# Multi-wavelength attention with layer norms and a routed mixture-of-experts feed-forward block

A Trainium2 kernel in raw Bass, and a series of changes to it. Each change is traced through the code, then its result is given.

Each engine runs its own program, and semaphores carry every dependency between engines; Pool first adds START to a list of them. Setup writes queries, keys and values to DRAM scratch, after which a flag selects either a pipelined attention path over 64 heads or a general path. The pipelined path also finishes the feed-forward part of the first 24 row tiles, so the closing phase handles `TAIL` groups of four tiles there and `NG` groups on the general path. In that closing phase the sync engine loads `w1_sb` and `w2_sb` into `ring` and each group's `xg` and `ag` into `scores`. The tensor, scalar and vector engines then pass each group through projection, layer norm, routing, experts and a final layer norm into `yo`, which the sync engine stores.

## The inputs

The reference program's inputs, by name, type and shape:

~~~text
L0_attn_x: float32 [4, 1024, 128]
L0_attn_Wq: float32 [128, 128]
L0_attn_bq: float32 [128]
L0_attn_Wk: float32 [128, 128]
L0_attn_bk: float32 [128]
L0_attn_Wv: float32 [128, 128]
L0_attn_bv: float32 [128]
L0_attn_Wo: float32 [128, 128]
L0_attn_bo: float32 [128]
L0_attn_phase_modulators: float32 [16, 16]
L0_attn_interference_weights: float32 [16]
L0_ffn_router_w: float32 [128, 9]
L0_ffn_router_b: float32 [9]
L0_ffn_w1: float32 [8, 128, 512]
L0_ffn_w2: float32 [8, 512, 128]
~~~

## The kernel

This version passes the check below. Parts that the changes do not touch are left out, as marked.

~~~python
from contextlib import ExitStack
import numpy as np
import concourse.bass as bass
from concourse import mybir
FP32 = mybir.dt.float32
I32 = mybir.dt.int32
ALU = mybir.AluOpType
ACT = mybir.ActivationFunctionType
AX = mybir.AxisListType
P = 128
B, S, E = 4, 1024, 128
H, D, W = 16, 8, 16
NE, F, NR = 8, 512, 9
KT = S // P
HALF = 512
NH = B * H
VC = 32
G = 4
QG = S // G
NCH = 2 * W
CK = KT // 2
SLOTS = 4
GT = 4
NG = B * S // (GT * P)
FC = F // P
TAIL = KT // GT
PAIRS = NH // 2
FIRST_PAIR = H // 2
SCALE = 1.0 / np.sqrt(D)
KERR = 2.7e-18 * 1000000.0
EPS = 1e-5
SAFE_SCORE = 9000.0
SAFE_PRODUCT = SAFE_SCORE / (SCALE * D)
MAGIC = 1.5 * 2.0 ** 23
TWO_PI = (6.28125, 0.0019352436065673828, 6.357301884918343e-08)
PI = 3.1415925
RSQRT_SEED = float(0x5F3759DF)
# ... lines 38 to 40 left out
VSTEPS = 10
START = 1
SP_FULLS, SP_FREES = KT + 2, KT + 1
def build(nc, x, wq, bq, wk, bk, wv, bv, wo, bo, pm, iw, rw, rb, w1, w2, out):
    qt_dram = nc.dram_tensor("qt_scratch", (B, P, S), FP32, kind="Internal").ap()
    kt_dram = nc.dram_tensor("kt_scratch", (B, P, S), FP32, kind="Internal").ap()
    v_dram = nc.dram_tensor("v_scratch", (B, P, KT, E), FP32, kind="Internal").ap()
    att_dram = nc.dram_tensor("att_scratch", (B * S // P, P, E), FP32, kind="Internal").ap()
    x_tiles = x.rearrange("b (t p) e -> (b t) p e", p=P)
    out_tiles = out.rearrange("b (t p) e -> (b t) p e", p=P)
    ctx = ExitStack()
    with ctx:
        def sb(name, shape, dt=FP32):
            return ctx.enter_context(nc.sbuf_tensor(name, shape, dt))
        def ps(name, shape):
            return ctx.enter_context(nc.psum_tensor(name, shape, FP32))
        def sem(name):
            return ctx.enter_context(nc.semaphore(name))
# ... lines 59 to 104 left out
        def apart(engine):
            engine.nop(nofuse=True)
# ... lines 107 to 119 left out
        CONST_DMAS = 12
        def sync_setup(sp):
            def everywhere(ap, n):
                return ap.rearrange("(o n) -> o n", o=1).to_broadcast([P, n])
# ... lines 124 to 130 left out
            for dst, src in loads:
                sp.dma_start(dst, src).then_inc(consts_loaded, 16)
            with sp.Fori(0, B) as b:
                sp.wait_ge(xT_ready, b + START)
                sp.dma_start(xa, x_tiles[bass.ds(b * KT, KT)].rearrange("t p e -> p t e")).then_inc(x_loaded, 16)
                sp.wait_ge(q_made, b + 1 + START)
                sp.dma_start(qt_dram[bass.ds(b, 1)].rearrange("o p s -> p (o s)"), qt[:, :]).then_inc(qkv_stored, 16)
# ... lines 138 to 141 left out
        def pool_setup(pool):
            for started in (xT_ready, q_made, k_made, v_mm, v_made, peak_made, qkv_stored, probs_ready, tr_full,
                            tr_read, att_made, att_stored, gen_scores, gen_tr, ff_x1, ff_gelu, ff_expert,
                            ff_added, ff_stored, tile_x1_made, tile_products, tile_out_free):
                pool.sem_inc(started, START)
            nc.gpsimd.memset(ident[:, :], 1.0)
# ... lines 148 to 160 left out
        def scalar_setup(act):
# ... lines 162 to 164 left out
            act.preload_act_table(ACT.Exp)
            with act.Fori(0, B) as b:
                act.wait_ge(q_mm, b + 1)
                act.wait_ge(qkv_stored, 48 * b + START)
# ... lines 169 to 172 left out
        def tensor_setup(pe):
            pe.wait_ge(consts_made, 1)
            pe.wait_ge(consts_loaded, 16 * CONST_DMAS)
            with pe.Fori(0, B) as b:
                pe.wait_ge(x_loaded, 16 * (b + 1))
                pe.wait_ge(k_made, b + START)
# ... lines 179 to 201 left out
        def vector_setup(dve):
# ... lines 203 to 224 left out
            nc.vector.tensor_scalar(wl_weight[:, :], wl_weight[:, :], 1.0 / W, None, ALU.mult)
            with dve.Fori(0, B) as b:
                dve.wait_ge(xT_ready, b + 1 + START)
                dve.wait_ge(v_mm, b + START)
# ... lines 229 to 251 left out
        def stepper(dve, signal, base, counted):
            def then(ins):
                ins.then_inc(signal, 1)
                counted[0] += 1
                dve.wait_ge(signal, base + counted[0])
            return then
        def over_tiles(row, nt):
            n = row.shape[1]
            return row[:, :].rearrange("p (o n) -> p o n", o=1).to_broadcast([P, nt, n])
        def wide(a, nt):
            return a.rearrange("p (t o) -> p t o", o=1).to_broadcast([P, nt, NR])
        def norm_views(a, nt):
            cols = [a[:, i * nt:(i + 1) * nt] for i in range(8, 11)]
            return (a[:, 0:6 * nt].rearrange("p (t s) -> p t s", s=6), a[:, 6 * nt:8 * nt].rearrange("p (t s) -> p t s", s=2), *cols)
        def route_views(a, nt):
            return [a[:, i * NR * nt:(i + 1) * NR * nt].rearrange("p (t r) -> p t r", r=NR) for i in range(7)]
        def layer_norm(then, src, dst, nt, views, dve):
            stats, mv, var_, y_, t_ = views
            src, dst = (a.rearrange("p (t e) -> p t e", e=E) for a in (src, dst))
            for t in range(nt):
                last = nc.vector.bn_stats(stats[:, t, :], src[:, t, :])
            then(last)
            apart(dve)
            for t in range(nt):
                last = nc.vector.bn_aggr(mv[:, t, :], stats[:, t, :])
            then(last)
            then(nc.vector.tensor_scalar(var_, mv[:, :, 1], EPS, None, ALU.add))
            then(nc.vector.tensor_scalar(y_.bitcast(I32), var_.bitcast(I32), -0.5, RSQRT_SEED, ALU.mult, ALU.add))
            for _ in range(4):
                then(nc.vector.tensor_tensor(t_, y_, y_, ALU.mult))
                then(nc.vector.scalar_tensor_tensor(t_, t_, -0.5, var_, ALU.mult, ALU.mult))
                then(nc.vector.scalar_tensor_tensor(y_, t_, 1.5, y_, ALU.add, ALU.mult))
            for t in range(nt):
                last = nc.vector.tensor_scalar(dst[:, t, :], src[:, t, :], mv[:, t, 0:1], y_[:, t:t + 1], ALU.subtract, ALU.mult)
            return last
# ... lines 287 to 289 left out
            def pick(dst, src):
                then(nc.vector.tensor_reduce(m4, src, axis=AX.X, op=ALU.max))
                then(nc.vector.tensor_tensor(eq, src, wide(m4, nt), ALU.is_equal))
                then(nc.vector.tensor_tensor(eq, eq, over_tiles(rank, nt), ALU.mult))
                then(nc.vector.tensor_reduce(m4, eq, axis=AX.X, op=ALU.max))
                then(nc.vector.tensor_tensor(dst, eq, wide(m4, nt), ALU.is_equal))
# ... lines 296 to 309 left out
        def load_qk(sp, b):
            sp.dma_start(qt[:, :], qt_dram[bass.ds(b, 1)].rearrange("o p s -> p (o s)")).then_inc(qk_loaded, 16)
            sp.dma_start(kt_[:, :], kt_dram[bass.ds(b, 1)].rearrange("o p s -> p (o s)")).then_inc(qk_loaded, 16)
        def load_v(sp, b):
            sp.dma_start(vv[:, :, :], v_dram[bass.ds(b, 1)].rearrange("o p t e -> p (o t) e")).then_inc(v_loaded, 16)
        def store_att(sp, b):
            for qh in range(2):
                sp.dma_start(att_dram[bass.ds(b * KT + 4 * qh, 4)].rearrange("q p e -> p q e"),
                             att[:, :, :].rearrange("p (qb qh) e -> p qh qb e", qh=2)[:, qh]).then_inc(att_stored, 16)
        km_ready = sem("km_ready")
# ... lines 320 to 338 left out
        def sync_main(sp):
            load_qk(sp, 0)
            load_v(sp, 0)
            with sp.Fori(1, B) as b:
                sp.wait_ge(sc_full, SP_FULLS * H * b)
                load_qk(sp, b)
# ... lines 345 to 349 left out
                apart(sp)
                with sp.Fori(0, KT) as t:
                    i = (b - 1) * KT + t
                    sp.wait_ge(tile_x1_made, i + START)
                    sp.dma_start(tile_x[:, :], x_tiles[bass.ds(i, 1)].rearrange("o p e -> p (o e)")).then_inc(tile_in, 16)
                    sp.dma_start(tile_att[:, :], att_dram[bass.ds(i, 1)].rearrange("o p e -> p (o e)")).then_inc(tile_in, 16)
                    sp.wait_ge(tile_products, i + START)
                    sp.dma_start(tile_w[:, :], w1.rearrange("d e f -> d (e f)")).then_inc(tile_w1, 16)
# ... lines 358 to 361 left out
        def copy_values(pool, n, buf):
            pool.wait_ge(v_loaded, 16 * (n // H + 1))
            pool.wait_ge(slot_free, NCH * (n - 1) + SLOTS)
            nc.gpsimd.tensor_copy(vh[:, buf, :, 0:D], vv[:, :, bass.ds((n % H) * D, D)]).then_inc(vh_ready, 1)
        def pool_main(pool):
# ... lines 367 to 369 left out
            nc.gpsimd.tensor_copy(vh[:, 1, :, 0:D], vv[:, :, D:2 * D]).then_inc(vh_ready, 1)
            with pool.Fori(1, FIRST_PAIR) as i:
                copy_values(pool, 2 * i, 0)
                copy_values(pool, 2 * i + 1, 1)
            with pool.Fori(0, PAIRS - FIRST_PAIR) as i:
                copy_values(pool, 2 * (i + FIRST_PAIR), 0)
                copy_values(pool, 2 * (i + FIRST_PAIR) + 1, 1)
                pool.wait_ge(tile_done, i + 1)
                pool.dma_start(out_tiles[bass.ds(i, 1)].rearrange("o p e -> p (o e)"), tile_out[:, :]).then_inc(tile_stored, 16)
                pool.wait_ge(tile_stored, 16 * (i + 1))
                pool.sem_inc(tile_out_free, 1)
        def scalar_main(act):
            act.preload_act_table(ACT.Exp)
            scale_bits = scales[0:1, :].bitcast(I32)
            scale = [act.alloc_register(f"scale_{w2}") for w2 in range(2)]
            def quads(n, first, last):
                with act.Fori(first, last) as quad:
                    for i in range(8):
                        pair, half, w2 = i // 4, (i // 2) % 2, i % 2
# ... lines 389 to 396 left out
                        nc.scalar.activation(ring[:, i % SLOTS, 0:cols],
                                             scores[:, bass.ds(n % 2, 1), half * CK:(half + 1) * CK, :].rearrange("p o k s -> p (o k s)")[:, 0:cols],
                                             ACT.Exp, scale=scale[w2]).then_inc(probs_ready, 1)
            with act.Fori(0, H) as n:
                quads(n, 0, 4)
            with act.Fori(0, PAIRS - FIRST_PAIR) as i:
                n = 2 * (i + FIRST_PAIR)
                quads(n, 0, 3)
# ... lines 405 to 411 left out
                quads(n + 1, 1, 4)
        def score_tile(pe, m, k, first=False):
            if k == 0:
                pe.wait_ge(km_ready, m + 1)
                if not first:
                    pe.wait_ge(sc_free, SP_FREES * m)
            elif k == 1:
                if not first:
                    pe.wait_ge(diff_ready, KT * m)
            else:
# ... lines 422 to 426 left out
        def transpose_colmax(pe, m, tile_no=None):
            pe.wait_ge(colmax_ready, m + 1)
            if tile_no is not None:
                pe.wait_ge(tile_hidden_copied, 4 * tile_no + 3)
            for t in range(KT):
                last = nc.tensor.transpose(sc[:, 0, t * P:(t + 1) * P], colmax[:, t * P:(t + 1) * P], ident[:, :])
            last.then_inc(sc_full, 1)
        def broadcast_rowmax(pe, m, slot_read=None):
            pe.wait_ge(sc_free, SP_FREES * (m + 1))
            if slot_read is not None:
                pe.wait_ge(*slot_read)
            for t in range(KT):
                last = nc.tensor.matmul(sc[:, 1, t * P:(t + 1) * P], rowmax[:, t:t + 1].to_broadcast([P, P]),
                                        ident[:, :], start=True, stop=True)
            last.then_inc(sc_full, 1)
# ... lines 442 to 456 left out
        def transpose_numer(pe, n, quad):
            pe.wait_ge(tr_read, 4 * n + quad + START)
            for pair in range(2):
                pe.wait_ge(pv_read, 8 * n + 2 * quad + pair + 1)
                for blk in range(4):
                    last = nc.tensor.transpose(tr[:, pair, blk * P:(blk + 1) * P],
                                               numer[:, pair, blk * P:(blk + 1) * P], ident[:, :])
            last.then_inc(tr_full, 1)
        def tile_attention(pe, i, n):
            pe.wait_ge(tile_in, 32 * (i + 1))
            pe.wait_ge(tr_read, 4 * n + 1 + START)
            nc.tensor.transpose(tr[:, 0, 0:P], tile_att[:, :], ident[:, :]).then_inc(tile_attT_ready, 1)
        def tile_projection(pe, i):
            pe.wait_ge(tile_attT_made, i + 1)
            nc.tensor.matmul(tr[:, 1, 0:E], tile_attT[:, :], wo_sb[:, :], start=True, stop=True).then_inc(tile_y, 1)
        def tile_transpose(pe, i):
            pe.wait_ge(tile_x1_made, i + 1 + START)
            nc.tensor.transpose(tr[:, 0, 0:P], tile_x1[:, :], ident[:, :]).then_inc(tile_x1T_ready, 1)
        def tile_router(pe, i):
            pe.wait_ge(tile_x1T_made, i + 1)
            nc.tensor.matmul(tr[:, 1, 0:NR], tile_x1T[:, :], rw_sb[:, :], start=True, stop=True).then_inc(tile_logits, 1)
        def tile_slice(pe, i, m, k):
            if k == 0:
                pe.wait_ge(tile_w1, 16 * (i + 1))
                pe.wait_ge(sc_free, SP_FREES * m + KT)
            elif k >= 2:
                pe.wait_ge(tile_hidden_copied, 4 * i + k - 1)
            for j in range(2 * FC):
                col = (2 * FC * k + j) * P
                last = nc.tensor.matmul(sc[:, k % 2, j * P:(j + 1) * P], tile_w[:, col:col + P], tile_x1T[:, :], start=True, stop=True)
            last.then_inc(tile_hidden, 1)
# ... lines 488 to 502 left out
        def head_products(pe, n, nxt, tile_no=None, part=0):
            buf = 1 if part == 2 else 0
            for quad in range(4):
                for wi in range(4):
# ... lines 507 to 515 left out
                    if nxt is not None:
                        if quad < 2:
                            score_tile(pe, nxt, 4 * quad + wi)
                        elif quad == 3 and wi == 0:
                            transpose_colmax(pe, nxt, tile_no if part == 1 else None)
                        elif quad == 3 and wi == 1:
                            broadcast_rowmax(pe, nxt, [None, (tile_hidden_copied, 4 * tile_no + 4), (tile_added, tile_no + 1)][part]
                                             if tile_no is not None else None)
                    if tile_no is not None and part == 1:
                        if quad == 1 and wi:
                            if wi == 1:
                                tile_attention(pe, tile_no, n)
                            elif wi == 2:
                                tile_projection(pe, tile_no)
                            else:
                                tile_transpose(pe, tile_no)
                        elif quad == 2:
                            tile_slice(pe, tile_no, nxt, wi)
                    if tile_no is not None and part == 2 and quad == 2:
                        tile_part_two(pe, tile_no, nxt, wi)
            transpose_numer(pe, n, 3)
        def tensor_main(pe):
            pe.wait_ge(qk_loaded, 32)
            for k in range(KT):
                score_tile(pe, 0, k, first=True)
            transpose_colmax(pe, 0)
            broadcast_rowmax(pe, 0)
            with pe.Fori(0, FIRST_PAIR) as i:
                head_products(pe, 2 * i, 2 * i + 1, part=1)
                head_products(pe, 2 * i + 1, 2 * i + 2, part=2)
            with pe.Fori(0, PAIRS - FIRST_PAIR - 1) as i:
                n = 2 * (i + FIRST_PAIR)
                head_products(pe, n, n + 1, i, 1)
                head_products(pe, n + 1, n + 2, i, 2)
            head_products(pe, NH - 2, NH - 1, PAIRS - FIRST_PAIR - 1, 1)
            head_products(pe, NH - 1, None, PAIRS - FIRST_PAIR - 1, 2)
        def mask_keys(dve, m, first=False):
            if not first:
                dve.wait_ge(sc_full, SP_FULLS * m - 1)
            dve.wait_ge(qk_loaded, 32 * (m // H + 1) if not first else 32)
            nc.vector.tensor_scalar(km[:, :], kt_[:, :], headmask[:, bass.ds(m % H, 1)], None, ALU.mult).then_inc(km_ready, 1)
        def copy_scores(dve, m, k):
            dve.wait_ge(sc_full, SP_FULLS * m + k + 1)
            nc.vector.tensor_copy(scores[:, bass.ds(m % 2, 1), k, :].rearrange("p o s -> p (o s)"), sc[:, k % 2, :]).then_inc(sc_free, 1)
        def column_max(dve, m, r):
            dve.wait_ge(sc_free, SP_FREES * m + KT)
            apart(dve)
            last = nc.vector.tensor_reduce(colmax[:, r * QG:(r + 1) * QG],
                                           scores[:, bass.ds(m % 2, 1), :, r * QG:(r + 1) * QG].rearrange("p o k q -> p (o q) k"),
                                           axis=AX.X, op=ALU.max)
            if r == G - 1:
                last.then_inc(colmax_ready, 1)
        def row_max(dve, m):
            dve.wait_ge(sc_full, SP_FULLS * m + KT + 1)
            nc.vector.tensor_reduce(rowmax[:, :], sc[:, 0, :].rearrange("p (t k) -> p t k", k=P), axis=AX.X,
                                    op=ALU.max).then_inc(sc_free, 1)
        def subtract_max(dve, m, k):
            if k == 0:
                dve.wait_ge(sc_full, SP_FULLS * (m + 1))
            tile_ = scores[:, bass.ds(m % 2, 1), k, :].rearrange("p o s -> p (o s)")
            nc.vector.tensor_tensor(tile_, tile_, sc[:, 1, :], ALU.subtract).then_inc(diff_ready, 1)
        def exponentials(dve, m, pair, first=False):
            base = VSTEPS * (8 * m + pair)
            y = scores[:, bass.ds(m % 2, 1), KT - 1, HALF:S].rearrange("p o s -> p (o s)")
            rest, power, probs = vrest[:, :], vpower[:, :], vprobs[:, pair % 2, :]
            then = stepper(dve, vexp_step, base, [0])
            dve.wait_ge(diff_ready, KT * (m + 1))
            if not first:
                dve.wait_ge(vexp_step, base)
            apart(dve)
            then(nc.vector.tensor_scalar(rest, y, scales_log2[:, bass.ds((2 * pair + 1) * H + m % H, 1)], EXP2_LOW, ALU.mult, ALU.max))
            then(nc.vector.tensor_scalar(power, rest, MAGIC, None, ALU.add))
            then(nc.vector.scalar_tensor_tensor(rest, power, -MAGIC, rest, ALU.add, ALU.subtract))
            then(nc.vector.tensor_scalar(power.bitcast(I32), power, -(MAGIC - 127.0), 2.0 ** 23, ALU.add, ALU.mult))
            then(nc.vector.tensor_scalar(probs, rest, -EXP2[4], EXP2[3], ALU.mult, ALU.add))
            then(nc.vector.tensor_tensor(probs, probs, rest, ALU.mult))
            for coefficient in (-EXP2[2], EXP2[1], -EXP2[0]):
                then(nc.vector.scalar_tensor_tensor(probs, probs, coefficient, rest, ALU.add, ALU.mult))
            nc.vector.scalar_tensor_tensor(probs, probs, 1.0, power, ALU.add, ALU.mult).then_inc(vexp_step, 1)
        def copy_numer(dve, n, quad, pair):
            dve.wait_ge(slot_free, SLOTS + NCH * n + 8 * quad + 4 * (pair + 1))
            dve.wait_ge(tr_full, 4 * n + quad + START)
            nc.vector.tensor_copy(numer[:, pair, :], pv[:, pair, :]).then_inc(pv_read, 1)
        def normalise(dve, n, quad):
            dve.wait_ge(tr_full, 4 * n + quad + 1 + START)
            blocks = tr[:, :, :].rearrange("p a (m c) -> p (a m) c", c=VC)
            nc.vector.reciprocal(recip[:, :], blocks[:, :, D]).then_inc(norm_step, 1)
            dve.wait_ge(norm_step, 8 * n + 2 * quad + 1)
            nc.vector.tensor_tensor(coef[:, :], recip[:, :],
                                    wl_wide[:, 2 * quad:2 * quad + 2, :, :].rearrange("p a t w -> p (a t w)"),
                                    ALU.mult).then_inc(norm_step, 1)
            dve.wait_ge(norm_step, 8 * n + 2 * quad + 2)
            nc.vector.tensor_tensor(parts[:, 2 * quad:2 * quad + 2, :, :, :].rearrange("p a t w d -> p (a t w) d"), blocks[:, :, 0:D],
                                    coef[:, :].rearrange("p (g o) -> p g o", o=1).to_broadcast([P, 32, D]),
                                    ALU.mult).then_inc(tr_read, 1)
        def sum_wavelengths(dve, n):
            dve.wait_ge(tr_read, 4 * (n + 1) + START)
            dve.wait_ge(att_stored, 32 * (n // H) + START)
            nc.vector.tensor_reduce(att[:, :, bass.ds((n % H) * D, D)], parts[:, :, :, :, :].rearrange("p a t w d -> p t d a w"),
                                    axis=AX.XY, op=ALU.add).then_inc(att_made, 1)
        def tile_part_one_vector(dve, i, step, then):
            if step == 0:
                dve.wait_ge(tile_in, 32 * (i + 1))
                dve.wait_ge(tile_attT_ready, i + 1)
                nc.vector.tensor_copy(tile_attT[:, :], tr[:, 0, 0:P]).then_inc(tile_attT_made, 1)
                then(nc.vector.tensor_tensor(tile_z[:, :], tile_x[:, :], bo_sb[:, :], ALU.add))
            elif step == 1:
                dve.wait_ge(tile_y, i + 1)
                then(nc.vector.tensor_tensor(tile_z[:, :], tile_z[:, :], tr[:, 1, 0:E], ALU.add))
                layer_norm(then, tile_z[:, :], tile_x1[:, :], 1, t_norm, dve).then_inc(tile_x1_made, 1)
            elif step == 2:
                dve.wait_ge(tile_x1T_ready, i + 1)
                nc.vector.tensor_copy(tile_x1T[:, :], tr[:, 0, 0:P]).then_inc(tile_x1T_made, 1)
            elif step == 3:
                dve.wait_ge(tile_logits, i + 1)
                then(nc.vector.tensor_tensor(t_lg, tr[:, 1, 0:NR].rearrange("p (t r) -> p t r", r=NR), over_tiles(rb_sb, 1), ALU.add))
                then(nc.vector.tensor_reduce(t_four[0], t_lg, axis=AX.X, op=ALU.max))
                nc.vector.tensor_tensor(t_lg, t_lg, wide(t_four[0], 1), ALU.subtract).then_inc(tile_logits_made, 1)
        def copy_hidden(dve, i, k):
            dve.wait_ge(tile_hidden, 4 * i + k + 1)
            if k == 0:
                dve.wait_ge(tile_products, i + START)
            nc.vector.tensor_copy(tile_h[:, k * S:(k + 1) * S], sc[:, k % 2, :]).then_inc(tile_hidden_copied, 1)
        def tile_gates(dve, i, then):
            dve.wait_ge(tile_exp, i + 1)
            route(then, t_route, t_four, 1)
            then(nc.vector.scalar_tensor_tensor(tile_z[:, :], tile_x1[:, :], t_route[6][:, 0, NE:NE + 1], tile_x1[:, :], ALU.mult, ALU.add))
        def tile_finish(dve, i, then):
            dve.wait_ge(tile_products, i + 1 + START)
            for e in range(NE - 1):
                then(nc.vector.scalar_tensor_tensor(tile_z[:, :], sc[:, 1, e * P:(e + 1) * P], t_route[6][:, 0, e:e + 1],
                                                    tile_z[:, :], ALU.mult, ALU.add))
            e = NE - 1
            nc.vector.scalar_tensor_tensor(tile_z[:, :], sc[:, 1, e * P:(e + 1) * P], t_route[6][:, 0, e:e + 1],
                                           tile_z[:, :], ALU.mult, ALU.add).then_inc(tile_added, 1)
            dve.wait_ge(tile_added, i + 1)
            dve.wait_ge(tile_out_free, i + START)
            layer_norm(then, tile_z[:, :], tile_out[:, :], 1, t_norm, dve).then_inc(tile_done, 1)
        def vector_head(dve, n, nxt, i=None, part=0, then=None, keys_for=None):
            shares = {0: 1, 1: 2, 3: 3, 5: 4, 8 if part == 1 else 7: 5, 9: 6, 13 if part else 11: 7}
            if nxt is not None:
                dve.wait_ge(probs_ready, NCH * n + START)
            for quad in range(4):
                for wi in range(4):
                    if quad == 2 and wi == 0 and part == 1:
                        tile_part_one_vector(dve, i, 3, then)
                    if wi == 0 and quad:
                        normalise(dve, n, quad - 1)
                    if wi % 2 == 1:
                        copy_numer(dve, n, quad, wi // 2)
                    if nxt is not None:
                        if quad < 2:
                            copy_scores(dve, nxt, 4 * quad + wi)
                        elif quad == 2:
                            column_max(dve, nxt, wi)
                        elif wi == 0:
                            row_max(dve, nxt)
                        elif wi < 3:
                            for k in range(4 * (wi - 1), 4 * wi):
                                subtract_max(dve, nxt, k)
                            if wi == 2 and keys_for is not None:
                                mask_keys(dve, keys_for)
                    if quad == 1 and wi and part == 1:
                        tile_part_one_vector(dve, i, wi - 1, then)
                    if quad == 2 and part == 1:
                        copy_hidden(dve, i, wi)
# ... lines 682 to 686 left out
                    if at in shares:
                        exponentials(dve, n, shares[at])
                    elif nxt is not None and at == 15:
                        exponentials(dve, nxt, 0)
            normalise(dve, n, 3)
            sum_wavelengths(dve, n)
        def vector_main(dve):
            mask_keys(dve, 0, first=True)
            for k in range(KT):
                copy_scores(dve, 0, k)
# ... lines 697 to 701 left out
            mask_keys(dve, 1)
            exponentials(dve, 0, 0, first=True)
            with dve.Fori(0, H) as n:
                vector_head(dve, n, n + 1, keys_for=n + 2)
            def pair(i, last):
                n = 2 * (i + FIRST_PAIR)
                counted = [0]
                then = stepper(dve, tile_step, TILE_STEPS * i, counted)
                vector_head(dve, n, n + 1, i, 1, then, keys_for=None if last else n + 2)
                vector_head(dve, n + 1, None if last else n + 2, i, 2, then, keys_for=None if last else n + 3)
                assert counted[0] == TILE_STEPS, counted
            with dve.Fori(0, PAIRS - FIRST_PAIR - 1) as i:
                pair(i, False)
            pair(PAIRS - FIRST_PAIR - 1, True)
        TILE_STEPS = 60
# ... lines 717 to 727 left out
        GEN_STEPS = 11
        def sync_general(sp):
            with sp.Fori(0, B) as b:
                sp.wait_ge(att_made, H * KT * b + START)
                load_qk(sp, b)
                load_v(sp, b)
                sp.wait_ge(att_made, H * KT * (b + 1) + START)
                store_att(sp, b)
        def tensor_general(pe):
            with pe.Fori(0, NH) as n:
                with pe.Fori(0, KT) as t:
                    j = n * KT + t
                    pe.wait_ge(gen_masked, j + 1)
# ... lines 741 to 753 left out
        def scalar_general(act):
            with act.Fori(0, NH * KT) as j:
                with act.Fori(0, W) as w:
                    act.wait_ge(gen_angle, j * W + w + 1)
                    nc.scalar.activation(g_c, g_t, ACT.Sin, scale=0.5).then_inc(gen_sine, 1)
                    act.wait_ge(gen_shifted, j * W + w + 1)
                    nc.scalar.activation(g_p, g_t, ACT.Exp, bias=g_neg, accum_out=g_z).then_inc(gen_exp, 1)
        def vector_general(dve):
            with dve.Fori(0, NH) as n:
                with dve.Fori(0, KT) as t:
                    j = n * KT + t
                    dve.wait_ge(qk_loaded, 32 * (n // H + 1))
# ... lines 766 to 772 left out
                    nc.vector.memset(g_acc, 0.0).then_inc(gen_read, 1)
                    with dve.Fori(0, W) as w:
                        dve.wait_ge(gen_read, j + 1)
                        i = j * W + w
# ... lines 777 to 799 left out
                        dve.wait_ge(gen_exp, i + 1)
                        nc.vector.reciprocal(g_max, g_z).then_inc(gen_step, 1)
                        dve.wait_ge(gen_step, done + 11)
                        nc.vector.tensor_tensor(g_coef, g_max, wl_weight[:, bass.ds(w, 1)], ALU.mult).then_inc(gen_weighed, 1)
                        dve.wait_ge(gen_weighed, 2 * i + 1)
                        nc.vector.scalar_tensor_tensor(g_acc, g_p, g_coef, g_acc, ALU.mult, ALU.add).then_inc(gen_weighed, 1)
                        dve.wait_ge(gen_weighed, 2 * i + 2)
                        apart(dve)
                    dve.wait_ge(gen_tr, j + 1 + START)
                    nc.vector.tensor_copy(g_pT, sc[:, 1, :]).then_inc(gen_tr_read, 1)
                    dve.wait_ge(gen_pv, j + 1)
                    dve.wait_ge(att_stored, 32 * (n // H) + START)
                    nc.vector.tensor_copy(att[:, bass.ds((t % 4) * 2 + t // 4, 1), bass.ds((n % H) * D, D)].rearrange("p o d -> p (o d)"),
                                          pv[:, 0, 0:D]).then_inc(att_made, 1)
        weights = ring[:, :, :].rearrange("p s c -> p (s c)")
        w1_sb = weights[:, 0:NE * F].rearrange("p (e f) -> p e f", f=F)
        w2_sb = weights[:, NE * F:2 * NE * F].rearrange("p (e c d) -> p e c d", e=NE, d=E)
        pool_area = scores[:, :, :, :].rearrange("p a k s -> p (a k s)")
        def area(i, n=1):
            return pool_area[:, i * HALF:(i + n) * HALF]
        tiles = lambda a: a.rearrange("p (t e) -> p t e", e=E)
        xg, ag, aT, z, x1, x1T, z2, yo = (area(i) for i in range(8))
        hT = area(8, 2 * FC).rearrange("p (a c t) -> p a c t", a=2, t=HALF)
        g_norm = norm_views(area(16), GT)
        g_route = route_views(area(17), GT)
        lg, ex, gates = g_route[0], g_route[1], g_route[6]
        g_four = [area(18)[:, i * GT:(i + 1) * GT] for i in range(3)]
        ff_weights = sem("ff_weights")
        ff_in = sem("ff_in")
        ff_attT, ff_attT_made = sem("ff_attT"), sem("ff_attT_made")
        ff_y, ff_x1, ff_x1T, ff_x1T_made = sem("ff_y"), sem("ff_x1"), sem("ff_x1T"), sem("ff_x1T_made")
        ff_logits, ff_logits_made, ff_exp = sem("ff_logits"), sem("ff_logits_made"), sem("ff_exp")
        ff_hidden, ff_gelu = sem("ff_hidden"), sem("ff_gelu")
        ff_expert, ff_added = sem("ff_expert"), sem("ff_added")
        ff_step = sem("ff_step")
        ff_out, ff_stored = sem("ff_out"), sem("ff_stored")
        def sync_ff(sp, groups):
            first = NG - groups
            sp.wait_ge(att_stored, 32 * B + START)
            sp.dma_start(w1_sb.rearrange("p e f -> p (e f)"), w1.rearrange("d e f -> d (e f)")).then_inc(ff_weights, 16)
            sp.dma_start(w2_sb.rearrange("p e c d -> p (e c d)"), w2.rearrange("p e c d -> p (e c d)")).then_inc(ff_weights, 16)
            with sp.Fori(0, groups) as g:
                sp.wait_ge(ff_x1, g + START)
                sp.dma_start(tiles(xg), x_tiles[bass.ds((g + first) * GT, GT)].rearrange("t p e -> p t e")).then_inc(ff_in, 16)
                sp.dma_start(tiles(ag), att_dram[bass.ds((g + first) * GT, GT)].rearrange("t p e -> p t e")).then_inc(ff_in, 16)
                sp.wait_ge(ff_out, g + 1)
                sp.dma_start(out_tiles[bass.ds((g + first) * GT, GT)].rearrange("t p e -> p t e"), tiles(yo)).then_inc(ff_stored, 16)
            sp.wait_ge(ff_stored, 16 * groups + START)
        def hidden(pe, g, e):
            for c in range(FC):
                i = e * FC + c
                if i < 4:
                    pe.wait_ge(ff_gelu, NE * FC * g + START)
                else:
                    pe.wait_ge(ff_gelu, NE * FC * g + i - 3 + START)
                nc.tensor.matmul(sc[:, (i // 2) % 2, (i % 2) * HALF:(i % 2 + 1) * HALF], w1_sb[:, e, c * P:(c + 1) * P], x1T,
                                 start=True, stop=True).then_inc(ff_hidden, 1)
        def expert_out(pe, g, e):
            pe.wait_ge(ff_gelu, NE * FC * g + (e + 1) * FC + START)
            pe.wait_ge(ff_added, (NE * g + e - 1 if e >= 1 else NE * g) + START)
            for t in range(GT):
                for c in range(FC):
                    last = nc.tensor.matmul(tr[:, e % 2, t * P:(t + 1) * P], hT[:, e % 2, c, t * P:(t + 1) * P], w2_sb[:, e, c, :],
                                            start=(c == 0), stop=(c == FC - 1))
            last.then_inc(ff_expert, 1)
        def tensor_ff(pe, groups):
            pe.wait_ge(ff_weights, 32)
            with pe.Fori(0, groups) as g:
                pe.wait_ge(ff_in, 32 * (g + 1))
                for t in range(GT):
                    last = nc.tensor.transpose(pv[:, 0, t * P:(t + 1) * P], tiles(ag)[:, t, :], ident[:, :])
                last.then_inc(ff_attT, 1)
                pe.wait_ge(ff_attT_made, g + 1)
                for t in range(GT):
                    last = nc.tensor.matmul(pv[:, 1, t * P:(t + 1) * P], aT[:, t * P:(t + 1) * P], wo_sb[:, :], start=True, stop=True)
                last.then_inc(ff_y, 1)
                pe.wait_ge(ff_x1, g + 1 + START)
                for t in range(GT):
                    last = nc.tensor.transpose(pv[:, 0, t * P:(t + 1) * P], tiles(x1)[:, t, :], ident[:, :])
                last.then_inc(ff_x1T, 1)
                pe.wait_ge(ff_x1T_made, g + 1)
                for t in range(GT):
                    last = nc.tensor.matmul(pv[:, 1, t * NR:(t + 1) * NR], x1T[:, t * P:(t + 1) * P], rw_sb[:, :], start=True, stop=True)
                last.then_inc(ff_logits, 1)
                hidden(pe, g, 0)
                for e in range(NE):
                    if e + 1 < NE:
                        hidden(pe, g, e + 1)
                    expert_out(pe, g, e)
        def scalar_ff(act, groups):
            with act.Fori(0, groups) as g:
                act.wait_ge(ff_logits_made, g + 1)
                nc.scalar.activation(ex, lg, ACT.Exp).then_inc(ff_exp, 1)
                for i in range(NE * FC):
                    act.wait_ge(ff_hidden, NE * FC * g + i + 1)
                    if i // FC >= 2 and i % FC == 0:
                        act.wait_ge(ff_expert, NE * g + i // FC - 1 + START)
                    elif i % FC == 0:
                        act.wait_ge(ff_expert, NE * g + START)
                    nc.scalar.activation(hT[:, (i // FC) % 2, i % FC, :], sc[:, (i // 2) % 2, (i % 2) * HALF:(i % 2 + 1) * HALF],
                                         ACT.Gelu).then_inc(ff_gelu, 1)
        def vector_ff(dve, groups):
            def body(g, then):
                dve.wait_ge(ff_in, 32 * (g + 1))
                then(nc.vector.tensor_tensor(tiles(z), tiles(xg), over_tiles(bo_sb, GT), ALU.add))
                dve.wait_ge(ff_attT, g + 1)
                nc.vector.tensor_copy(aT, pv[:, 0, :]).then_inc(ff_attT_made, 1)
                dve.wait_ge(ff_y, g + 1)
                then(nc.vector.tensor_tensor(z, z, pv[:, 1, :], ALU.add))
                layer_norm(then, z, x1, GT, g_norm, dve).then_inc(ff_x1, 1)
                dve.wait_ge(ff_x1T, g + 1)
                nc.vector.tensor_copy(x1T, pv[:, 0, :]).then_inc(ff_x1T_made, 1)
                dve.wait_ge(ff_logits, g + 1)
                then(nc.vector.tensor_tensor(lg, pv[:, 1, 0:GT * NR].rearrange("p (t r) -> p t r", r=NR), over_tiles(rb_sb, GT), ALU.add))
                then(nc.vector.tensor_reduce(g_four[0], lg, axis=AX.X, op=ALU.max))
                nc.vector.tensor_tensor(lg, lg, wide(g_four[0], GT), ALU.subtract).then_inc(ff_logits_made, 1)
                dve.wait_ge(ff_exp, g + 1)
                route(then, g_route, g_four, GT)
                for t in range(GT):
                    last = nc.vector.scalar_tensor_tensor(tiles(z2)[:, t, :], tiles(x1)[:, t, :], gates[:, t, NE:NE + 1],
                                                          tiles(x1)[:, t, :], ALU.mult, ALU.add)
                then(last)
                for e in range(NE):
                    dve.wait_ge(ff_expert, NE * g + e + 1 + START)
                    if e:
                        dve.wait_ge(ff_added, NE * g + e + START)
                    for t in range(GT):
                        last = nc.vector.scalar_tensor_tensor(tiles(z2)[:, t, :], tr[:, e % 2, t * P:(t + 1) * P], gates[:, t, e:e + 1],
                                                              tiles(z2)[:, t, :], ALU.mult, ALU.add)
                    last.then_inc(ff_added, 1)
                dve.wait_ge(ff_added, NE * (g + 1) + START)
                dve.wait_ge(ff_stored, 16 * g + START)
                layer_norm(then, z2, yo, GT, g_norm, dve).then_inc(ff_out, 1)
            with dve.Fori(0, groups) as g:
                counted = [0]
                body(g, stepper(dve, ff_step, FF_STEPS * g, counted))
                assert counted[0] == FF_STEPS, counted
        FF_STEPS = 53
# ... lines 938 to 950 left out
        def _(pool):
            pool_setup(pool)
            pool.wait_ge(flag_ready, 1)
            safe = pool.value_load(flag[0:1, 0:1], min_val=0, max_val=1)
            with pool.If(safe == 1):
                pool_main(pool)
            with pool.Else():
                pool.nop()
        @block.scalar
        def _(act):
            scalar_setup(act)
            act.wait_ge(flag_ready, 1)
            safe = act.value_load(flag[0:1, 0:1], min_val=0, max_val=1)
            with act.If(safe == 1):
                scalar_main(act)
                scalar_ff(act, TAIL)
            with act.Else():
                scalar_general(act)
                scalar_ff(act, NG)
        @block.tensor
        def _(pe):
            tensor_setup(pe)
            pe.wait_ge(flag_ready, 1)
            safe = pe.value_load(flag[0:1, 0:1], min_val=0, max_val=1)
            with pe.If(safe == 1):
                tensor_main(pe)
                tensor_ff(pe, TAIL)
            with pe.Else():
                tensor_general(pe)
                tensor_ff(pe, NG)
        @block.vector
        def _(dve):
            vector_setup(dve)
            dve.wait_ge(flag_ready, 1)
            safe = dve.value_load(flag[0:1, 0:1], min_val=0, max_val=1)
            with dve.If(safe == 1):
                vector_main(dve)
                vector_ff(dve, TAIL)
            with dve.Else():
                vector_general(dve)
                vector_ff(dve, NG)
_INS = ["L0_attn_x", "L0_attn_Wq", "L0_attn_bq", "L0_attn_Wk", "L0_attn_bk", "L0_attn_Wv", "L0_attn_bv",
        "L0_attn_Wo", "L0_attn_bo", "L0_attn_phase_modulators", "L0_attn_interference_weights",
        "L0_ffn_router_w", "L0_ffn_router_b", "L0_ffn_w1", "L0_ffn_w2"]
def lay_out(name, a):
    a = np.asarray(a)
    if name == "L0_ffn_w1":
        a = a.transpose(1, 0, 2)
    elif name == "L0_ffn_w2":
        a = a.reshape(NE, FC, P, E).transpose(2, 0, 1, 3)
    return np.ascontiguousarray(a)
def kernel(**inputs):
    import concourse.bacc as bacc
    from concourse.bass_utils import run_bass_kernel_spmd
    nc = bacc.Bacc("TRN2", target_bir_lowering=False, num_devices=1)
    arrays, args = {}, []
    for name in _INS:
        a = lay_out(name, inputs[name])
        arrays[f"in_{name}"] = a
        args.append(nc.dram_tensor(f"in_{name}", a.shape, mybir.dt.from_np(a.dtype), kind="ExternalInput").ap())
    args.append(nc.dram_tensor("out", (B, S, E), FP32, kind="ExternalOutput").ap())
# ... lines 1012 to 1015 left out
~~~

## The check

Each version is built for the chip and then run in the instruction-level simulator with its race detector on. The run must end, and the outputs must be finite and agree with the reference within bounds. A version can fail by a data race (a PSUM bank conflict among them), a semaphore race, a deadlock, NaN or inf, wrong values, a read of memory that it has not written, or a refusal by the build. The simulator fills memory that was never written with NaN and refuses most reads of bytes that still belong to an earlier tile.

## Change 1, to the kernel above

~~~diff
--- before.py
+++ after.py
@@ -835,15 +835,22 @@
         ff_out, ff_stored = sem("ff_out"), sem("ff_stored")
         def sync_ff(sp, groups):
             first = NG - groups
+            def load(g):
+                sp.dma_start(tiles(xg), x_tiles[bass.ds((g + first) * GT, GT)].rearrange("t p e -> p t e")).then_inc(ff_in, 16)
+                sp.dma_start(tiles(ag), att_dram[bass.ds((g + first) * GT, GT)].rearrange("t p e -> p t e")).then_inc(ff_in, 16)
+            def store(g):
+                sp.dma_start(out_tiles[bass.ds((g + first) * GT, GT)].rearrange("t p e -> p t e"), tiles(yo)).then_inc(ff_stored, 16)
             sp.wait_ge(att_stored, 32 * B + START)
+            load(0)
             sp.dma_start(w1_sb.rearrange("p e f -> p (e f)"), w1.rearrange("d e f -> d (e f)")).then_inc(ff_weights, 16)
             sp.dma_start(w2_sb.rearrange("p e c d -> p (e c d)"), w2.rearrange("p e c d -> p (e c d)")).then_inc(ff_weights, 16)
-            with sp.Fori(0, groups) as g:
+            with sp.Fori(1, groups) as g:
                 sp.wait_ge(ff_x1, g + START)
-                sp.dma_start(tiles(xg), x_tiles[bass.ds((g + first) * GT, GT)].rearrange("t p e -> p t e")).then_inc(ff_in, 16)
-                sp.dma_start(tiles(ag), att_dram[bass.ds((g + first) * GT, GT)].rearrange("t p e -> p t e")).then_inc(ff_in, 16)
-                sp.wait_ge(ff_out, g + 1)
-                sp.dma_start(out_tiles[bass.ds((g + first) * GT, GT)].rearrange("t p e -> p t e"), tiles(yo)).then_inc(ff_stored, 16)
+                load(g)
+                sp.wait_ge(ff_out, g)
+                store(g - 1)
+            sp.wait_ge(ff_out, groups)
+            store(groups - 1)
             sp.wait_ge(ff_stored, 16 * groups + START)
         def hidden(pe, g, e):
             for c in range(FC):
~~~

The change makes `sync_ff` load the first group's `xg` and `ag` ahead of the weights, and makes its loop load each later group before it stores the previous group's `yo`. Two things are to be checked: whether `ff_x1` at `g + START` means that all reads of the previous group's `xg` and `ag` are over, and whether `sync_ff` reaches every store that `vector_ff` awaits through `ff_stored`.

`vector_ff` reads `xg` in the add into `z`, which goes through `then` and so waits for completion. The tensor engine reads `ag` in the transposes whose last one raises `ff_attT`; the vector engine waits for that and for `ff_y` before the `layer_norm` that raises `ff_x1`, once per group. With Pool's START of 1, `ff_x1` at g + 1 means that groups 0 to g - 1 have passed that point, so `load(g)` overwrites only bytes already read. `load(0)` stays behind `att_stored` at 129.

Group g of `vector_ff` waits for `ff_stored` at 16 * g + 1 before it writes `yo`. Group 1 needs 17, which is `store(0)`. Trip 1 reaches that store after `ff_x1` at 2 and `ff_out` at 1, both raised by group 0, whose own store wait is START alone. Trip g likewise needs only groups up to g - 1. The last store follows `sp.wait_ge(ff_out, groups)`, so 2 or 8 stores are issued and 16 * groups + START is met.

Verdict: it passes the check.

Result: the version passed the check.

## Change 2, to the kernel above

~~~diff
--- before.py
+++ after.py
@@ -863,7 +863,6 @@
                                             start=(c == 0), stop=(c == FC - 1))
             last.then_inc(ff_expert, 1)
         def tensor_ff(pe, groups):
-            pe.wait_ge(ff_weights, 32)
             with pe.Fori(0, groups) as g:
                 pe.wait_ge(ff_in, 32 * (g + 1))
                 for t in range(GT):
~~~

The change removes the wait of `tensor_ff` on `ff_weights`, the only one on that semaphore in the code shown. Two things are to be checked: whether the waits that remain place the arrival of `w1_sb` and `w2_sb` before the matmuls of `hidden` and `expert_out` that read them, and whether `ff_in` alone orders the first transposes into `pv` after the last earlier use of `pv`.

SP starts `w1_sb`, `w2_sb`, then group 0's `xg` and `ag`, in that order on one queue. All four have 128 as the outermost dimension on both sides, so the Trainium skill's page "DMA: Bandwidth & Descriptors" gives each k = 16: every engine carries a share of each. It also states that a semaphore increment lands only after every earlier write from that engine. `pe.wait_ge(ff_in, 32 * (g + 1))` needs 32 in group 0, thus both increments of all 16 engines, and each comes behind that engine's share of both weights. `hidden` and `expert_out` follow that wait in program order, so the weights have landed.

On the pipelined path `copy_numer` reads `pv` 8 times a head, 512 times in all, and the last `transpose_numer` makes the tensor engine wait for `pv_read` at 8 * 63 + 6 + 1 + 1 = 512 before `tensor_ff` starts. On the general path the last copy from `pv` raises `att_made` to 513, `store_att` follows, and `sync_ff` loads only after `att_stored` at 129. Both paths are ordered.

Verdict: it passes the check.

Result: the version passed the check.

## Change 3, on top of change 1

~~~diff
--- before.py
+++ after.py
@@ -870,7 +870,6 @@
                                             start=(c == 0), stop=(c == FC - 1))
             last.then_inc(ff_expert, 1)
         def tensor_ff(pe, groups):
-            pe.wait_ge(ff_weights, 32)
             with pe.Fori(0, groups) as g:
                 pe.wait_ge(ff_in, 32 * (g + 1))
                 for t in range(GT):
@@ -888,6 +887,7 @@
                 for t in range(GT):
                     last = nc.tensor.matmul(pv[:, 1, t * NR:(t + 1) * NR], x1T[:, t * P:(t + 1) * P], rw_sb[:, :], start=True, stop=True)
                 last.then_inc(ff_logits, 1)
+                pe.wait_ge(ff_weights, 32)
                 hidden(pe, g, 0)
                 for e in range(NE):
                     if e + 1 < NE:
~~~

The change moves the wait of `tensor_ff` on `ff_weights` from before the group loop to inside it, just ahead of the first call of `hidden`. Two things are to be checked: whether every read of `w1_sb` and `w2_sb` on the tensor engine comes after that wait, and whether `ff_in` alone orders the group's first transposes into `pv` after the last earlier use of `pv`.

On the tensor engine, `w1_sb` is the stationary operand in `hidden` and `w2_sb` the moving operand in `expert_out`. `tensor_ff` calls `hidden(pe, g, 0)` directly after the moved wait, and the loop over experts comes after that. The two weight transfers add 16 each, and 32 is their full sum, so neither can be part way when the wait passes. The earlier instructions of a group read `ag`, `aT`, `x1`, `x1T`, `ident`, `wo_sb` and `rw_sb`. Every read of the weights is therefore behind the wait.

The first transposes write `pv[:, 0, ...]` once `ff_in` holds 32. On the pipelined path the final `transpose_numer` has already held the tensor engine until `pv_read` is 512, the total of 8 copies for 64 heads. On the general path the last copy out of `pv` brings `att_made` to 513, `store_att` waits for it, and `load(0)` waits for `att_stored` at 129. In later groups the wait on `ff_x1T_made` has closed the last read of `pv[:, 0, :]`. The transposes are ordered in every case.

Verdict: it passes the check.

Result: the version passed the check.

## Change 4, on top of change 1

~~~diff
--- before.py
+++ after.py
@@ -870,7 +870,6 @@
                                             start=(c == 0), stop=(c == FC - 1))
             last.then_inc(ff_expert, 1)
         def tensor_ff(pe, groups):
-            pe.wait_ge(ff_weights, 32)
             with pe.Fori(0, groups) as g:
                 pe.wait_ge(ff_in, 32 * (g + 1))
                 for t in range(GT):
~~~

The change removes the wait on `ff_weights` from `tensor_ff`, in the version where `sync_ff` issues `load(0)` before the two weight transfers. Two things are to be checked: whether `ff_in` alone orders the first transposes into `pv` after the last earlier use of `pv`, and whether the remaining waits ensure that `w1_sb` and `w2_sb` have landed before `hidden` and `expert_out` read them.

The first transposes write `pv[:, 0, ...]` after `ff_in` reaches 32. On the pipelined path the last `transpose_numer` has held the tensor engine until `pv_read` is 8 * 63 + 6 + 1 + 1 = 512, which counts every `copy_numer`. On the general path `att_made` at 513 precedes the last `store_att`, and `load(0)` waits for `att_stored` at 129. `pv` is free.

SP starts `load(0)` first, then `w1_sb`, then `w2_sb`. Group 0's `ff_in` at 32 covers `xg` and `ag` but neither weight transfer: by the Trainium skill's page "DMA: Bandwidth & Descriptors" an increment follows the earlier writes of its engine, and the weights are later ones. The tensor engine then waits on `ff_attT_made`, `ff_x1` and `ff_x1T_made`, which descend from `load(0)`, and on `ff_gelu` at START, which Pool's setup supplies.

So the first matmul of `hidden(pe, 0, 0)` can read `w1_sb[:, 0, 0:P]`, part of `ring`, while the 2 MiB transfer still writes it. `expert_out` has the same fault on `w2_sb`, but comes later in program order. This is a data race on `ring`.

Verdict: it fails with a data race.

Result: the version failed with a data race.

~~~text
RaceCondition: Single-core race (core 0)
READ(ring) without proper synchronization with prior op WRITE(ring) that updates ff_weights to 16, but this READ only waited on ff_weights >= 0. The prior op is SDMA packets on HWDGE queue of SP (qSPDynamicHW) engines 0,1,2,3,4,5,6,7,8,9,10,11,12,13,14,15 (#146 on engine 0).
Prior Instruction I-184 :  SP DMACopy out=[dt.float32@ring_set:[[16384, 128], [1, 4096]]] in=[dt.float32@in_L0_ffn_w1_set:[[4096, 128], [1, 4096]]] queue=qSPDynamicHW mode=Copy oob_is_err=True cce_op=AluOpType.bypass single_packet=False ant_dge_precooked=True  update:S[ff_weights]+=16
[cut]
~~~
